# A change to a kernel

A Trainium2 kernel in raw Bass for eight cores. Each change is traced through the code before it is run; then its result is given, and at the end why.

## The inputs

From the reference program:

~~~python
kernel_name = 'mk_decoder_postln_d2_seqx_r8_21abf2'
~~~

The reference program's inputs, by name, type and shape, before any split over the cores:

~~~text
x: float32 [2, 512, 128]
ctx_768: float32 [2, 77, 96]
mask_1x1xSxS2_bk0: bool [1, 1, 512, 77]
L0_attn_ln_g: float32 [128]
L0_attn_ln_b: float32 [128]
L0_attn_Wq: float32 [128, 128]
L0_attn_bq: float32 [128]
L0_attn_Wk: float32 [128, 128]
L0_attn_bk: float32 [128]
L0_attn_Wv: float32 [128, 128]
L0_attn_bv: float32 [128]
L0_attn_Wo: float32 [128, 128]
L0_attn_bo: float32 [128]
L0_xattn_ln_gamma: float32 [128]
L0_xattn_ln_beta: float32 [128]
L0_xattn_Wq: float32 [128, 1024]
L0_xattn_Wkv: float32 [96, 2048]
L0_xattn_Wo: float32 [1024, 128]
L0_xattn_bo: float32 [128]
L0_ffn_shared_w1: float32 [512, 128]
L0_ffn_shared_b1: float32 [512]
L0_ffn_shared_w2: float32 [128, 512]
L0_ffn_shared_b2: float32 [128]
L0_ffn_router_w: float32 [8, 128]
L0_ffn_router_b: float32 [8]
L0_ffn_spec_w1: float32 [8, 512, 128]
L0_ffn_spec_b1: float32 [8, 512]
L0_ffn_spec_w2: float32 [8, 128, 512]
L0_ffn_spec_b2: float32 [8, 128]
L1_attn_ln_w: float32 [128]
L1_attn_ln_b: float32 [128]
L1_attn_Wq: float32 [128, 128]
L1_attn_Wk: float32 [128, 128]
L1_attn_Wv: float32 [128, 256]
L1_attn_Wb: float32 [128, 4]
L1_attn_o_norm_w: float32 [64]
L1_attn_Wo: float32 [256, 128]
L1_xattn_Wq: float32 [128, 128]
L1_xattn_bq: float32 [128]
L1_xattn_Wk: float32 [96, 128]
L1_xattn_bk: float32 [128]
L1_xattn_Wv: float32 [96, 128]
L1_xattn_bv: float32 [128]
L1_xattn_Wo: float32 [128, 128]
L1_xattn_bo: float32 [128]
L1_xattn_ln_gamma: float32 [128]
L1_xattn_ln_beta: float32 [128]
L1_ffn_gate_w: float32 [8, 128]
L1_ffn_expert_gate: float32 [8, 352, 128]
L1_ffn_expert_up: float32 [8, 352, 128]
L1_ffn_expert_down: float32 [8, 128, 352]
L1_ffn_shared_gate: float32 [352, 128]
L1_ffn_shared_up: float32 [352, 128]
L1_ffn_shared_down: float32 [128, 352]
~~~

## The kernel

This version passes the check below. Parts that the changes do not touch are left out, as marked.

~~~python
import numpy as np
import concourse.bass as bass
from concourse import mybir
from contextlib import ExitStack
FP = mybir.dt.float32
U32 = mybir.dt.uint32
I32 = mybir.dt.int32
U8 = mybir.dt.uint8
F16 = mybir.dt.float16
BF16 = mybir.dt.bfloat16
ALU = mybir.AluOpType
ACT = mybir.ActivationFunctionType
AX = mybir.AxisListType
CORES = 8
P = 128
B, S, D = 2, 512, 128
HT = S // P
OT = HT - 1
CTX, CD = 77, 96
XH, XD = 16, 64
XI = XH * XD
UH = XH // 2
UC = UH // 2
UNITS = 2 * HT
LAG = 3
E = 8
NE = E + 1
F0 = 512
C0 = F0 // P
# ... lines 30 to 32 left out
GH, GK, GV = 4, 32, 64
CH = 32
# ... lines 35 to 38 left out
EH = 16
EP = EH * CTX
EK = (EP + P - 1) // P
XP = XH // 2
# ... lines 43 to 52 stand in the diff
Y_HEAD = (4, 7)
MAGIC = float(0x5F3759DF)
# ... lines 55 to 62 left out
RTOT = _o
TABS = [("head8", 128), ("low_incl", CH), ("low16", CH), ("ehead", EH),
# ... lines 65 to 70 left out
TTOT = _o
def program(nc, a):
    ctx = ExitStack()
    with ctx:
        def sb(name, shape, dt=FP):
            return ctx.enter_context(nc.sbuf_tensor(name, shape, dt))
        def sem(name):
            return ctx.enter_context(nc.semaphore(name))
        ps = ctx.enter_context(nc.psum_tensor("ps", [P, 8, 512], FP))
        ident = sb("ident", [P, P])
        tabs = sb("tabs", [P, TTOT])
        cols = sb("cols", [P, len(COLS)])
        valid = sb("valid", [P, HT])
        rows = sb("rows", [P, RTOT])
        spread = sb("spread", [CTX, EK * P])
# ... lines 86 to 100 left out
        we = sb("we", [P, 2, 128])
        wekv = sb("wekv", [CD, 256])
        def tab(n):
            return tabs[:, TOFF[n][0]:TOFF[n][0] + TOFF[n][1]]
# ... lines 105 to 111 left out
        pre = sb("pre", [P, HT, D])
        bn6 = sb("bn6", [P, B * HT, 6])
        bn2 = sb("bn2", [P, B * HT, 2])
        rt = sb("rt", [P, 3, 64])
# ... lines 116 to 139 left out
        FW = GU + C1 * D
        FROOM = NE * FW
        FSLOTS = 5
        ARENA = FROOM + 8064 + FSLOTS * FW
        arena = sb("arena", [P, ARENA])
        cut = Carve(arena, 0, ARENA)
        a_oth, a_zo, a_xdT = cut(HT, D), cut(HT, D), cut(S)
        a_q, a_prod, a_th, a_o = cut(S), cut(S), cut(S), cut(S)
        a_v = a_prod
        a_end = cut.at
# ... lines 150 to 156 stand in the diff
        b_vo = cut(XK, P)
        b_pT = cut(XK, P)
        b_end = cut.at
        fw = arena[:, 0:FROOM].bitcast(F16).rearrange("p (s e f) -> p s e f", s=2, e=NE)
        cut = Carve(arena, FROOM, ARENA)
        hp = cut(2 * 2 * C0 * 512 // 2).bitcast(F16).rearrange("p (a s c n) -> p a s c n", a=2, s=2, n=512)
        cut = Carve(arena, FROOM, ARENA)
# ... lines 164 to 175 left out
        d_end = cut.at
        assert max(b_end, d_end) <= ARENA - FSLOTS * FW
        f_stage = Carve(arena, ARENA - FSLOTS * FW, ARENA)(FSLOTS, FW)
        cut = Carve(arena, max(b_end, FROOM + 4096), ARENA - FSLOTS * FW)
        xs = cut(S).bitcast(F16).rearrange("p (s n) -> p s n", s=2)
# ... lines 181 to 188 stand in the diff
        inv_back = inv_a.rearrange("p (j a m) -> p a m j", a=2, m=NM)
        d_T = wx[:, 0:3 * S].rearrange("p (w n) -> p w n", w=3)
        d_wT = wx[:, 3 * S:3 * S + P]
# ... lines 192 to 201 stand in the diff
        f_xs = flat[:, 3072:3072 + P].bitcast(F16).rearrange("p (s n) -> p s n", s=2)
        c_stage = [flat[:, 2 * F0 * k:2 * F0 * (k + 1)] for k in range(4)] + [f_stage[:, k, 0:2 * F0] for k in range(FSLOTS)]
        sems = {}
        def s(name):
            if name not in sems:
                sems[name] = sem(name)
            return sems[name]
# ... lines 209 to 236 left out
        def need(eng, *names):
            for n in names:
                if n in LATER_NAMES:
                    eng.wait_ge(s("in_later"), 16 * len(LATER))
                elif n in BEHIND_NAMES:
                    eng.wait_ge(s("in_behind"), 16 * len(BEHIND))
                else:
                    eng.wait_ge(s("in_" + n), 16)
        A, AD, X, F, G, EX, H = range(7)
# ... lines 246 to 251 left out
        def unit(u):
            o = UH * CTX * (u % 2)
            return b_s[:, u // 2 % 3, o:o + UH * CTX].rearrange("p (h k) -> p h k", k=CTX)
        def vT(p, k):
            o = XW * p + P * (k - p)
            return b_vT[:, o:o + P]
        def per_head(u, at):
            o = at + UH * (u % 6)
            return sm[:, o:o + UH]
        IN_B = 6
# ... lines 262 to 276 left out
        B_MAX, B_SUM, B_RS = 0, 208, 448
# ... lines 278 to 318 left out
        def _(pool):
# ... lines 320 to 326 stand in the diff
            def root(n, v, y, rows=P):
                pool.wait_ge(s("v_ready"), roots[0] + 1)
# ... lines 329 to 342 stand in the diff
            pool.wait_ge(s("c_acc"), NE - 1 + HT)
# ... lines 344 to 347 left out
            nc.gpsimd.memset(e_kT[:, EP:EK * P], 0.0).then_inc(s("d_zero"), 1)
            pool.wait_ge(s("d_pair"), 2)
            nc.gpsimd.tensor_tensor(k_root, k_sq, plus_half[:, 0:1].to_broadcast([P, NM]), ALU.pow).then_inc(
# ... lines 351 to 360 left out
            nc.gpsimd.tensor_tensor(wdo[:, :, :], wdo[:, :, :],
                                    col("d_on").unsqueeze(1).to_broadcast([P, 2, 128]), ALU.mult).then_inc(
                s("d_wdo"), 1)
            pool.wait_ge(s("e_side"), 1)
            nc.gpsimd.tensor_tensor(e_kT[:, 0:EP].rearrange("p (h k) -> p h k", k=CTX),
                                    e_k1[:, :].unsqueeze(1).to_broadcast([P, EH, CTX]),
                                    tab("ehead").unsqueeze(2).to_broadcast([P, EH, CTX]),
                                    ALU.mult).then_inc(s("e_kT"), 1)
# ... lines 369 to 375 stand in the diff
                nc.gpsimd.tensor_tensor(fw[:, 1, e, :], f_stage[:, e % FSLOTS, :], fw[:, 0, e, :],
                                        ALU.subtract).then_inc(s("f_split_pool"), 1)
            for e in range(BY_DVE_F, NE - 1):
                f_low_part(e)
            root(GH, rt[:, 0, 0:GH], rt[:, 2, 0:GH])
# ... lines 381 to 391 left out
        def _(act):
            def turn(use, g=None, b=None, dst=None, w=S):
                act.wait_ge(s("turned"), use + 1)
                kw = {}
                if g:
                    kw["scale"] = col(g)
                if b:
                    kw["bias"] = col(b)
                nc.scalar.activation(xT[:, 0:w] if dst is None else dst, ps[:, TURN_BANK[use], 0:w], ACT.Identity,
                                     **kw).then_inc(s("xT_ready"), 1)
            def high_c(e):
                act.wait_ge(s("in_stage%d" % e), 16)
                nc.scalar.activation(cw[:, 0, e, :], c_stage[e], ACT.Copy, scale=WS).then_inc(
                    s("c_whigh"), 1)
            def high_f(e):
                act.wait_ge(s("in_stage%d" % (len(c_stage) - FSLOTS + e % FSLOTS)), 16 * (e // FSLOTS + 2))
                nc.scalar.activation(fw[:, 0, e, :], f_stage[:, e % FSLOTS, :], ACT.Copy, scale=WS).then_inc(
                    s("f_whigh"), 1)
            def scale_f(e):
                act.wait_ge(s("f_whigh"), e + 1)
                stage = f_stage[:, e % FSLOTS, :]
                nc.scalar.activation(stage, stage, ACT.Copy, scale=WS).then_inc(s("f_scaled"), 1)
# ... lines 414 to 417 left out
            need(act, "cols")
            turn(A, "a_g", "a_b")
            turn(AD, "a_g", None, a_xdT)
            act.wait_ge(s("a_q_ps"), 1)
            nc.scalar.activation(a_q, ps[:, 0, :], ACT.Identity, bias=col("a_bq")).then_inc(s("a_q"), 1)
            act.wait_ge(s("a_gap"), 1)
# ... lines 424 to 443 stand in the diff
                    q = slice(XD * k, XD * k + XD)
                    ins = nc.scalar.activation(
                        b_vT.rearrange("p (c n) -> p c n", n=XZ)[q, 4 * g:4 * g + 4, CTX * k:CTX * k + CTX],
# ... lines 447 to 465 stand in the diff
                    ins = nc.scalar.activation(unit(u)[:, j, :], score_ps(u)[:, j // UC, j % UC, :], ACT.Exp,
# ... lines 467 to 473 stand in the diff
                t = u // 2
                if 0 <= u < UNITS:
                    for k0, k1 in ([(0, 4)] if u % 2 == 0 else [(8, XK)]):
                        act.wait_ge(s("b_turn_ps"), 3 * t + (1 if k0 == 0 else 3))
                        nc.scalar.activation(b_pT[:, k0:k1, :],
                                             ps[:, 4, 0:P * (k1 - k0)].rearrange("p (c n) -> p c n", n=P),
                                             ACT.Copy).then_inc(s("b_pT_act"), 1)
                if 1 <= i <= UNITS:
                    b_exp(i - 1)
# ... lines 483 to 490 stand in the diff
                s("c_x_high"), 1)
            act.wait_ge(s("turned"), F + 1)
            nc.scalar.activation(xs[:, 0, P * OT:S], ps[:, OWN_BANK, 0:P], ACT.Copy, scale=XS).then_inc(
                s("x_high"), 1)
            act.wait_ge(s("x_low"), 1)
            nc.scalar.activation(xT[:, 0:P * OT], ps[:, TURN_BANK[F], 0:P * OT], ACT.Copy)
            nc.scalar.activation(xT[:, P * OT:S], ps[:, OWN_BANK, 0:P], ACT.Copy).then_inc(s("xT_ready"), 1)
            need(act, "fb1")
            c_done(act, IN_B - 1)
            for g in range(NE):
                if g >= 2:
                    act.wait_ge(s("c_y"), g - 1)
                for c in range(C0 + 1):
                    if c < C0:
                        if g >= 2:
                            act.wait_ge(s("c_low"), C0 * (g - 2) + c + 1)
                        act.wait_ge(s("c_h_ps"), C0 * g + c + 1)
                        nc.scalar.activation(hid[:, g % 2, c, :], ps[:, c, :], ACT.Gelu_apprx_tanh,
                                             bias=fb1[:, g, c:c + 1], scale=1.0 / (XS * WS)).then_inc(s("c_h"), 1)
                    if c >= 1:
                        act.wait_ge(s("c_h"), C0 * g + c)
                        nc.scalar.activation(hp[:, g % 2, 0, c - 1, :], hid[:, g % 2, c - 1, :], ACT.Copy,
                                             scale=HS).then_inc(s("c_high"), 1)
# ... lines 514 to 535 left out
            nc.scalar.activation(beta.rearrange("p (b t h) -> p b t h", b=2, t=2), keys[:, :, :, GH * GK:KB], ACT.Tanh,
                                 scale=0.5).then_inc(s("d_tanh"), 1)
# ... lines 538 to 540 left out
            nc.scalar.activation(d_T[:, 0, 2 * P:S], ps[:, 6, 0:2 * P], ACT.Copy).then_inc(s("d_turn"), 1)
# ... lines 542 to 546 left out
            nc.scalar.activation(d_T[:, 2, P * OT:S], ps[:, 7, 3 * P:S], ACT.Copy).then_inc(s("d_turn"), 1)
# ... lines 548 to 552 left out
            for w in range(2):
                nc.scalar.activation(d_L.rearrange("p (h t) i -> p h t i", h=GH)[:, :, :, CH * w + HB:CH * w + CH],
                                     ps[:, 0:GH, :].rearrange("p h (t j) -> p h t j", t=HT)[:, :, :, HB:CH],
                                     ACT.Copy, scale=low_par[:, w:w + 1]).then_inc(s("d_lower"), 1)
# ... lines 557 to 560 left out
            nc.scalar.activation(d_P, ps[:, 0:GH, P * OT + 2 * CH:P * OT + 3 * CH], ACT.Copy).then_inc(s("d_pt"), 1)
            act.wait_ge(s("e_side_ps"), 1)
            nc.scalar.activation(e_k1[:, :], ps[:, 7, 256:256 + CTX], ACT.Copy).then_inc(s("e_side"), 1)
# ... lines 564 to 570 stand in the diff
            for t in range(HT):
                for h in range(GH):
                    ins = nc.scalar.activation(d_r[:, t, h, 0:GV], d_v[:, t, h, :], ACT.Copy,
                                               scale=k_root[:, GH * t + h:GH * t + h + 1])
                ins.then_inc(s("d_r"), 1)
            def first(t):
                act.wait_ge(s("d_first_ps"), t + 1)
                nc.scalar.activation(d_vb[:, t, :], ps[:, t, 0:GH * 96], ACT.Copy).then_inc(s("d_first_act"), 1)
            def taken(t):
                act.wait_ge(s("d_taken_ps"), t + 1)
                nc.scalar.activation(d_g[:, t, :], ps[:, R2_BANK[t], 0:GH * 96], ACT.Copy).then_inc(s("d_taken_act"), 1)
            def solved(t):
                act.wait_ge(s("d_uw_ps"), t + 1)
                nc.scalar.activation(d_uw[:, t].rearrange("p h w -> p (h w)"), ps[:, t, 0:GH * 96],
                                     ACT.Copy).then_inc(s("d_uw"), 1)
            def transition(n):
                act.wait_ge(s("d_mt"), n)
                nc.scalar.activation(d_m[:, n, :], ps[:, (n + 1) % 2, 384:384 + GK], ACT.Copy, scale=-1.0).then_inc(
                    s("d_m"), 1)
# ... lines 590 to 607 left out
            transition(11)
            solved(3)
            nc.scalar.activation(d_wo, ps[:, OT, 0:GH * 96].rearrange("p (h w) -> p h w", h=GH)[:, :, GV:96],
                                 ACT.Copy).then_inc(s("d_uw"), 1)
            transition(12)
# ... lines 613 to 620 stand in the diff
            for w in range(2):
                if w == 1:
# ... lines 623 to 626 left out
            nc.scalar.activation(d_oT, ps[:, 5, 0:2 * P].rearrange("p (w n) -> p w n", w=2), ACT.Copy).then_inc(
                s("d_oT"), 1)
            table(ACT.Exp)
            scale_f(8)
            turn(EX, w=P)
            act.wait_ge(s("e_qt_ps"), 1)
# ... lines 633 to 646 stand in the diff
            turn(H, w=P)
            def f_high(g):
# ... lines 649 to 651 left out
                nc.scalar.activation(f_hp[:, g % FS, 0], f_hid[:, g % FS], ACT.Copy).then_inc(s("f_high"), 1)
            for g in range(NE):
# ... lines 654 to 656 left out
                nc.scalar.activation(f_hid[:, g % FS].rearrange("p c n -> p (c n)"), ps[:, 2 + 2 * (g % 2), 0:C1 * P],
                                     ACT.Silu, scale=1.0 / (XS * WS)).then_inc(s("f_silu"), 1)
                if g == 0:
                    act.wait_ge(s("r_shift"), 1)
                    nc.scalar.activation(r_e(1), r_e(1), ACT.Tanh, scale=0.5).then_inc(s("r_tanh"), 1)
# ... lines 662 to 665 left out
        def _(dve):
            done = [0]
            def link(ins, between=None):
                done[0] += 1
                ins.then_inc(s("dve_chain"), 1)
                at = done[0]
                if between:
                    between()
                dve.wait_ge(s("dve_chain"), at)
# ... lines 675 to 696 left out
            def inv_sqrt_one(v, guard, op, n=P):
                V, half, part, w, y = (rt[0:n, 0, 32 + k:33 + k] for k in range(5))
# ... lines 699 to 783 left out
            def route_by_gap():
                at = which_ones(HT, r_l(0))
                top, half = r_top(HT), 0.5 / (WS * HS)
# ... lines 787 to 790 left out
            def route(eps, beside):
                L, Ex = r_l(1), r_e(1)
                den, total, inv, two, weight = (sm[:, o:o + n] for o, n in ((448, E), (300, 1), (308, 1), (312, 1),
                                                                         (316, 1)))
                den = den.unsqueeze(1)
# ... lines 796 to 845 left out
            nc.vector.tensor_tensor(pre[:, :, :], ps[:, 5, :].rearrange("p (t d) -> p t d", t=HT),
                                    pre[:, :, :], ALU.add).then_inc(s("a_yadd"), 1)
# ... lines 848 to 850 left out
            def split_c(e):
                c_high_done(dve, e)
                nc.vector.scalar_tensor_tensor(cw[:, 1, e, :], c_stage[e], WS, cw[:, 0, e, :], ALU.mult,
                                               ALU.subtract).then_inc(s("c_split"), 1)
            def b_add(t):
# ... lines 856 to 863 stand in the diff
                if u >= 0 and u % 2 == 1:
# ... lines 865 to 867 left out
                if i < UNITS:
                    dve.wait_ge(s("b_sc"), i + 1)
                    nc.vector.tensor_reduce(per_head(i, B_MAX).rearrange("p (b j) -> p b j", b=2), score_ps(i), AX.X,
                                            ALU.max, negate=True).then_inc(s("b_max"), 1)
                if i in BESIDE:
                    split_c(BESIDE[i])
                if 1 <= i <= UNITS:
# ... lines 875 to 880 stand in the diff
                    dve.wait_ge(s("b_yadd"), t)
                    ins = stats(pre, t - 1, t)
            link(ins)
            means(0, OT)
            apply(pre, res, root(rt[:, 2, 0:OT], nc.vector.tensor_scalar(rt[:, 0, 0:OT], bn2[:, 0:OT, 1], EPS, None,
# ... lines 886 to 896 left out
            low_x("x_high", 1, OWN_BANK, slice(P * OT, S), xs).then_inc(s("x_low"), 1)
# ... lines 898 to 908 left out
            def c_low(g):
                for c in range(C0):
                    dve.wait_ge(s("c_high"), C0 * g + c + 1)
                    nc.vector.scalar_tensor_tensor(hp[:, g % 2, 1, c, :], hid[:, g % 2, c, :], HS,
                                                   hp[:, g % 2, 0, c, :], ALU.mult,
                                                   ALU.subtract).then_inc(s("c_low"), 1)
            def split_f(e):
                dve.wait_ge(s("f_whigh"), e + 1)
                nc.vector.scalar_tensor_tensor(fw[:, 1, e, :], f_stage[:, e % FSLOTS, :], WS, fw[:, 0, e, :], ALU.mult,
# ... lines 918 to 924 stand in the diff
                                                    accum_out=K_SQ))
                nc.vector.tensor_scalar(K_SQ, K_SQ, 1e-24, None, ALU.max).then_inc(s("v_ready"), 1)
                roots[0] += 1
            def e_keys_scaled():
                dve.wait_ge(s("v_root"), roots[0])
                nc.vector.tensor_scalar(e_kv[:, 0:128], e_kv[:, 0:128], K_ROOT, None, ALU.mult).then_inc(s("e_kn"), 1)
# ... lines 931 to 1017 left out
            for sz in (2, 4, 8):
                g, step = HB // (2 * sz), 2 * sz * (CH + 1)
                parts = 2 if sz == 8 else 1
# ... lines 1021 to 1096 left out
            for h in range(GH):
                link(nc.vector.scalar_tensor_tensor(pre[:, OT, :], ps[:, Y_HEAD[h % 2], P * (h // 2):P * (h // 2) + P],
                                                    yy[:, h:h + 1], pre[:, OT, :], ALU.mult, ALU.add))
            norm_own()
            qp, vv = ps[:, 1, 0:P], rt[:, 0, 48:49]
            dve.wait_ge(s("e_qsq"), 1)
            yy = root_one(vv, 1e-24, ALU.max)
# ... lines 1104 to 1117 stand in the diff
            y = root_one(bn2[:, OT, 1:2], EPS, ALU.add)
            link(nc.vector.scalar_tensor_tensor(pre[:, OT, :], z[:, OT, :], y, res[:, OT, :], ALU.mult, ALU.add))
            norm_own()
            dve.wait_ge(s("z_ready"), TILES_BEFORE[H] + 1)
            link(nc.vector.tensor_copy(pre[:, OT, :], res[:, OT, :]))
            low_x("x_high", 2, TURN_BANK[H], slice(0, P), f_xs).then_inc(s("x_low"), 1)
# ... lines 1124 to 1148 left out
        def _(pe):
            mm = nc.tensor.matmul
            def turn(use, src, tiles=range(HT)):
                for n, t in enumerate(tiles):
                    pe.wait_ge(s("z_ready"), TILES_BEFORE[use] + n + 1)
                    ins = nc.tensor.transpose(ps[:, TURN_BANK[use], 128 * n:128 * n + 128], src[:, t, :], ident[:, :])
                ins.then_inc(s("turned"), 1)
            def keep_warm(n, bank, w=512, at=0, start=True):
                for _ in range(n):
                    mm(ps[:, bank, at:at + w], warm[:, 0:128], warm[:, 0:w], start=start, stop=True,
                       skip_group_check=not start)
# ... lines 1160 to 1177 left out
            for g in range(2):
# ... lines 1179 to 1181 left out
                ins.then_inc(s("b_fold_ps"), 1)
# ... lines 1183 to 1189 left out
            for g in range(2):
# ... lines 1191 to 1193 left out
                ins.then_inc(s("b_fold_ps"), 1)
            pe.wait_ge(s("a_th"), 1)
            for g in range(2):
                if g == 1:
                    pe.wait_ge(s("b_fold"), B_FOLD["k"] + 2)
                for c in range(4 * g, 4 * g + 4):
                    o = XI + P * c
                    ins = mm(ps[:, (4, 7)[g], CTX * (c - 4 * g):CTX * (c - 4 * g + 1)], wxkv[:, o:o + P], ctxT[:, :],
# ... lines 1202 to 1213 stand in the diff
                    pe.wait_ge(s("a_yadd"), 1)
                for k in range(4 * g, min(4 * g + 4, XK)):
                    ps_k = ps[:, (3, 5, 4)[g], P * (k - 4 * g):P * (k - 4 * g) + P]
                    pairs = [p for p in range(XP) if k in over(p)]
# ... lines 1218 to 1228 stand in the diff
                if u >= 2:
# ... lines 1230 to 1236 stand in the diff
                    bank = 2 * (u % 2) + b
                    o = UC * CTX * (2 * half + b)
                    mm(ps[:, bank, 0:UC * CTX], ident_b[:, :],
                       mask_b[:, t, :].unsqueeze(1).to_broadcast([P, UC, CTX]), start=True, stop=False,
                       skip_group_check=True)
# ... lines 1242 to 1244 left out
            def b_turn_p(t, k0, k1, bank):
                for k in range(k0, k1):
                    w = min(P, XH * CTX - P * k)
                    ins = nc.tensor.transpose(ps[0:w, bank, P * (k - k0):P * (k - k0) + P],
                                              b_s[:, t % 3, P * k:P * k + w], ident[:, :])
                ins.then_inc(s("b_turn_ps"), 1)
# ... lines 1251 to 1256 stand in the diff
                    if t >= 1:
                        pe.wait_ge(s("b_pT_act"), 2 * t)
# ... lines 1259 to 1265 left out
            def b_project(t):
                if t >= 2:
                    pe.wait_ge(s("b_yadd"), t - 1)
                for k in range(XK):
# ... lines 1270 to 1275 stand in the diff
                    w = min(P, XH * CTX - P * k)
                    ins = mm(ps[:, Y_BANK[t], 0:128], b_pT[0:w, k, :], b_vo[0:w, k, :], start=(k == 0),
# ... lines 1278 to 1310 left out
            def c_hidden(g):
# ... lines 1312 to 1314 left out
                for c in range(C0):
                    if g == 0 and c == 2:
                        logits(0, 6)
                    if g >= 1:
                        pe.wait_ge(s("c_h"), C0 * (g - 1) + c + 1)
# ... lines 1320 to 1325 left out
            def c_out(g):
                if g >= 2:
                    pe.wait_ge(s("c_acc"), g - 1)
                def part(c, t, out, first):
                    for i, (p, q) in enumerate(PASSES):
                        ins = mm(out,
                                 hp[:, g % 2, p, c, 128 * t:128 * t + 128],
                                 cw[:, q, g, F0 + D * c:F0 + D * c + D],
                                 start=(first and i == 0), stop=(c == C0 - 1 and i == 2), skip_group_check=True)
                    return ins
                if g < NE - 1:
                    for c in range(C0):
                        pe.wait_ge(s("c_low"), C0 * g + c + 1)
                        for t in range(HT):
# ... lines 1340 to 1349 stand in the diff
                    c_hidden(g)
                if g >= 1:
# ... lines 1352 to 1394 left out
            nc.tensor.transpose(ps[:, 7, 3 * P:S], d_raw[:, HT, :], ident[:, :]).then_inc(s("d_turn_ps"), 1)
# ... lines 1396 to 1409 left out
            keep_warm(W[19], 3)
            nc.tensor.transpose(ps[:, 7, 256:256 + CTX], e_kv[:, 0:128], ident[0:CTX, 0:CTX]).then_inc(
                s("e_side_ps"), 1)
            pe.wait_ge(s("d_vsilu"), 1)
            for n, (k0, k1) in enumerate(VG):
# ... lines 1415 to 1422 stand in the diff
            pe.wait_ge(s("d_lower"), 2)
            def in_pairs(out, left, right, heads, start, stop):
                for h in heads:
                    for c in range(CT // 2):
                        q = slice(2 * CH * c, 2 * CH * c + 2 * CH)
                        ins = mm(out[q, 96 * h:96 * h + 96], left(h)[q, :], right[q, 96 * h:96 * h + 96],
                                 start=start(h), stop=stop, tile_position=(2 * CH * c, 2 * CH * c),
                                 skip_group_check=True)
# ... lines 1431 to 1456 left out
            def d_new(n):
                t, c = divmod(n, CT)
                q, o = slice(CH * c, CH * c + CH), GV * (n // len(SB))
                for h in range(GH):
                    ins = mm(ps[GK * h:GK * h + GK, SB[n % len(SB)], o:o + GV], d_kq[q, t, h, :], d_uw[q, t, h, 0:GV],
                             start=(n < len(SB)), stop=(n == 0), tile_position=(CH * c, GK * h),
                             skip_group_check=True)
                return ins
            def transition(n):
                t, c = divmod(n, CT)
                q = slice(CH * c, CH * c + CH)
                for h in range(GH):
                    ins = mm(ps[GK * h:GK * h + GK, (n + 1) % 2, 384:384 + GK], d_uw[q, t, h, GV:96],
                             d_kq[q, t, h, :], start=True, stop=True, tile_position=(CH * c, GK * h))
                ins.then_inc(s("d_mt"), 1)
            def d_against_state(n):
                c = n - CT * OT
                for w, side in enumerate((d_wT[:, CH * c:CH * c + CH], d_T[:, 2, CH * n:CH * n + CH])):
                    for h in range(GH):
                        k = slice(GK * h, GK * h + GK)
                        ins = mm(ps[CH * c:CH * c + CH, h, GV * w:GV * w + GV], side[k, :], d_S[k, n, :],
                                 start=(w == 0), stop=(w == 0), tile_position=(GK * h, CH * c),
                                 skip_group_check=True)
# ... lines 1480 to 1559 left out
            for h in range(GH):
                for c in range(CT):
                    q = slice(CH * c, CH * c + CH)
                    ins = mm(ps[q, h, GV:2 * GV], d_P[q, h, :], d_uw[q, OT, h, 0:GV], start=False, stop=True,
                             tile_position=(CH * c, CH * c), skip_group_check=True)
# ... lines 1565 to 1582 left out
            turn(EX, res, (OT,))
            pe.wait_ge(s("xT_ready"), EX + 1)
            mm(ps[:, 1, 0:P], xT[:, 0:P], we[:, 0, :], start=False, stop=True).then_inc(s("e_qt_ps"), 1)
            keep_warm(W[12], 6)
            pe.wait_ge(s("e_qs"), 1)
# ... lines 1588 to 1611 stand in the diff
            def f_hidden(g):
# ... lines 1613 to 1645 left out
def tables():
# ... lines 1647 to 1657 left out
    vm = (r[:, None] // CTX == h[None, :]) & (r[:, None] < EP)
    t["vmask"] = vm.reshape(EK, P, 144).transpose(1, 0, 2).reshape(P, EK * 144)
    tabs = np.concatenate([np.asarray(t[n], np.float32) for n, _ in TABS], 1)
    spread = (np.arange(CTX)[:, None] == r[None, :] % CTX) & (r[None, :] < EP)
    return tabs, spread.astype(np.float32)
def kernel(**inputs):
# ... lines 1664 to 1666 left out
    tabs, spread = tables()
# ... lines 1668 to 1702 left out
    for core in range(CORES):
        b, own = divmod(core, HT)
        after = P * (own + 1)
# ... lines 1706 to 1719 left out
~~~

## The check

Each version is built for the chip and then run in the instruction-level simulator with its race detector on. The run must end, and the outputs must be finite and agree with the reference within bounds. A version can fail by a data race, a semaphore race, a deadlock, NaN or inf, wrong values, a read of memory that it has not written, or a refusal by the build. The simulator fills memory that was never written with NaN and refuses most reads of bytes that still belong to an earlier tile. The race detector takes semaphore waits and drains, with what follows from them, as order. Queue order serves between TensorE's matmuls and transposes, except in the row-tile case below; on another engine it does not order a compute instruction's write after an earlier compute instruction's read, whatever the distance. It also counts as data races, when nothing orders them, two engines on one PSUM bank and 32-partition quadrant, reads included; two matmuls from different row tiles of one tiling mode into one bank and quadrant; and two Pool instructions in which different Q7 cores both read or both write the same 16 partitions, the cores being counted from each operand's start partition. A wait on an engine's compute instruction covers its earlier compute instructions. Most reads of SBUF or PSUM bytes last written under another tensor's name are refused, padding included.

## Change 1, to the kernel above

~~~diff
--- before.py
+++ after.py
@@ -43,10 +43,10 @@
 XK = (XH * CTX + P - 1) // P
 XW = 3 * P
 XZ = XW + 2 * CTX - P
-B_FOLD = {"k": 0, "qT": 2, "vT": 4, "z": 6, "vo": 9}
+B_FOLD = {"k": 0, "qT": 2, "vT": 4, "z": 6, "vo": 10}
 KQ = HT + 1
 KB = GH * GK + GH
-W = (28, 2, 4, 14, 8, 22, 4, 1, 19, 3, 3, 12, 8, 3, 17, 3, 0, 5, 2, 0, 3, 2, 4, 4, 3)
+W = (19, 2, 4, 5, 3, 18, 4, 1, 19, 3, 3, 12, 8, 3, 17, 3, 0, 5, 2, 0, 3, 2, 4, 3, 3, 6)
 XS, WS, HS = 2.0 ** 10, 2.0 ** 6, 2.0 ** 4
 PASSES = ((0, 0), (0, 1), (1, 0))
 X_PASSES = ((0, 0), (1, 0), (0, 1))
@@ -150,7 +150,7 @@
         cut = Carve(arena, 0, ARENA)
         b_s = cut(3, XH * CTX)
         assert cut.at >= a_end
-        b_kT = cut(XP, 2, CTX)
+        b_kT = cut(XP, CTX)
         b_qT = cut(XP, P)
         b_z = cut(XP * 2 * CTX)
         b_vT = cut(XP * XZ)
@@ -181,8 +181,8 @@
         flat = hid[:, :, :, :].rearrange("p a c n -> p (a c n)")
         cut = Carve(cwf, 0, NE * 2 * F0)
         d_m, d_X = cut(NC, GK), cut(NM, 2 * CH)
-        e_kT, e_vb, e_pT = cut(EK * P), cut(EK, 144), cut(EK, P)
-        e_qs, e_q, e_o, e_oT = cut(D), cut(P), cut(D), cut(P)
+        e_kT, e_vb, e_pT = cut(EK * P), cut(EK, P), cut(EK, P)
+        e_qs, e_q, e_den, e_oT = cut(D), cut(P), cut(P), cut(P)
         INV_A, INV_X, INV_T = (wx, 2048), (wx, 3072), (cwf, NE * 2 * F0 - 256)
         assert cut.at <= INV_T[1]
         inv_a, inv_x = wx[:, 2048:2048 + HB * CH], wx[:, 3072:3072 + HB * CH]
@@ -192,10 +192,12 @@
         d_g = flat[:, 0:HT * GH * 96].rearrange("p (t n) -> p t n", t=HT)
         d_L = flat[:, 2048:2048 + 2 * NM * CH].rearrange("p (m j) -> p m j", j=2 * CH)
         d_oT = wx[:, 3 * S + P:3 * S + 3 * P].rearrange("p (w n) -> p w n", w=2)
-        e_kv = sb("e_kv", [CTX, 272])
+        e_kv = sb("e_kv", [CTX, 256])
         e_k1 = sb("e_k1", [P, CTX])
         e_sq = sb("e_sq", [CTX, 128])
         VG = [(k, min(k + 3, EK)) for k in range(0, EK, 3)]
+        E_PLACE = {0: (3, 0), 3: (4, 0), 5: (5, 0), 8: (6, 0), 1: (0, 0), 6: (1, 0), 9: (2, 0), 2: (0, 1), 7: (1, 1), 4: (2, 1)}
+        E_POS = {k: n for n, k in enumerate((0, 3, 5, 8, 1, 2, 6, 7, 9, 4))}
         FS = 4
         f_hid = flat[:, 0:FS * C1 * P].rearrange("p (a c n) -> p a c n", a=FS, c=C1)
         f_hp = flat[:, FS * C1 * P:2 * FS * C1 * P].bitcast(F16).rearrange("p (a s c n) -> p a s c n", a=FS, s=2, c=C1)
@@ -320,7 +322,6 @@
             nc.gpsimd.memset(wscale[:, :], WS).then_inc(s("w_scale"), 1)
             nc.gpsimd.memset(minus_half[:, :], -0.5).then_inc(s("w_scale"), 1)
             nc.gpsimd.memset(plus_half[:, :], 0.5).then_inc(s("w_scale"), 1)
-            nc.gpsimd.memset(b_kT, 0.0).then_inc(s("b_zero"), 1)
             nc.gpsimd.memset(b_vT, 0.0).then_inc(s("b_zero"), 1)
             pool.wait_ge(s("w_scale"), 3)
             roots = [0]
@@ -329,14 +330,16 @@
                 roots[0] += 1
                 nc.gpsimd.tensor_tensor(y, v, minus_half[0:rows, 0:1].to_broadcast([rows, n]), ALU.pow).then_inc(
                     s("v_root"), 1)
-            def weigh(u):
+            def weigh(u, n=UH):
                 pool.wait_ge(s("b_rs"), u + 1)
-                nc.gpsimd.tensor_tensor(unit(u), unit(u), per_head(u, B_RS).unsqueeze(2).to_broadcast([P, UH, CTX]),
+                nc.gpsimd.tensor_tensor(unit(u)[:, 0:n, :], unit(u)[:, 0:n, :],
+                                        per_head(u, B_RS)[:, 0:n].unsqueeze(2).to_broadcast([P, n, CTX]),
                                         ALU.mult).then_inc(s("b_prob"), 1)
             for at in range(2):
                 root(HT, rt[:, 0, HT * at:HT * at + HT], rt[:, 2, HT * at:HT * at + HT])
-            for u in range(UNITS):
+            for u in range(UNITS - 1):
                 weigh(u)
+            weigh(UNITS - 1, UH // 2)
             root(OT, rt[:, 0, 0:OT], rt[:, 2, 0:OT])
             root(1, V_ONE, Y_ONE)
             root(1, K_SQ, K_ROOT, CTX)
@@ -369,7 +372,7 @@
             vm = tab("vmask").rearrange("p (k n) -> p k n", k=EK)
             for n, (k0, k1) in enumerate(VG):
                 pool.wait_ge(s("e_side"), n + 2)
-                nc.gpsimd.tensor_tensor(e_vb[:, k0:k1, :], e_vb[:, k0:k1, :], vm[:, k0:k1, :],
+                nc.gpsimd.tensor_tensor(e_vb[:, k0:k1, :], e_vb[:, k0:k1, :], vm[:, k0:k1, 0:P],
                                         ALU.mult).then_inc(s("e_vb"), 1)
             def f_low_part(e):
                 pool.wait_ge(s("f_scaled"), e - BY_DVE_F + 1)
@@ -424,20 +427,19 @@
             nc.scalar.activation(a_th, ps[:, 4, :], ACT.Tanh, scale=0.5 * 8.0 ** -0.5).then_inc(s("a_th"), 1)
             act.wait_ge(s("a_v_ps"), 1)
             nc.scalar.activation(a_v, ps[:, 3, :], ACT.Identity, bias=col("a_bv")).then_inc(s("a_v"), 1)
-            act.wait_ge(s("b_zero"), 2)
+            act.wait_ge(s("b_zero"), 1)
             for g in range(2):
                 act.wait_ge(s("b_fold_ps"), B_FOLD["k"] + g + 1)
                 for k in range(2):
                     q = slice(XD * k, XD * k + XD)
                     ins = nc.scalar.activation(
-                        b_kT[q, 4 * g:4 * g + 4, k, :],
+                        b_kT[q, 4 * g:4 * g + 4, :],
                         ps[q, 6 + g, 0:4 * CTX].rearrange("p (c n) -> p c n", c=4), ACT.Copy)
                 ins.then_inc(s("b_fold"), 1)
             for g in range(2):
                 act.wait_ge(s("b_fold_ps"), B_FOLD["qT"] + g + 1)
                 nc.scalar.activation(b_qT[:, 4 * g:4 * g + 4, :], ps[:, g, :].rearrange("p (c n) -> p c n", c=4),
                                      ACT.Copy).then_inc(s("b_fold"), 1)
-            high_c(0)
             for g in range(2):
                 act.wait_ge(s("b_fold_ps"), B_FOLD["vT"] + g + 1)
                 for k in range(2):
@@ -447,19 +449,19 @@
                         ps[q, (4, 7)[g], 0:4 * CTX].rearrange("p (c n) -> p c n", c=4), ACT.Copy)
                 ins.then_inc(s("b_fold"), 1)
             def b_keys(g):
-                n = 2 * CTX * min(3, XP - 3 * g)
-                o = 6 * CTX * g
                 act.wait_ge(s("b_fold_ps"), B_FOLD["z"] + g + 1)
-                nc.scalar.activation(b_z[:, o:o + n], ps[:, g, 0:n], ACT.Copy, scale=XD ** -0.5).then_inc(s("b_fold"), 1)
+                half, k = divmod(g, 2)
+                nc.scalar.activation(b_z.rearrange("p (c k n) -> p c k n", k=2, n=CTX)[:, 4 * half:4 * half + 4, k, :],
+                                     ps[:, half + 2 * k, 0:4 * CTX].rearrange("p (c n) -> p c n", n=CTX), ACT.Copy,
+                                     scale=XD ** -0.5).then_inc(s("b_fold"), 1)
             def b_out_values(g):
                 n = min(4, XK - 4 * g)
                 act.wait_ge(s("b_fold_ps"), B_FOLD["vo"] + g + 1)
                 nc.scalar.activation(b_vo[:, 4 * g:4 * g + n, :],
                                      ps[:, (3, 5, 4)[g], 0:P * n].rearrange("p (c n) -> p c n", c=n),
                                      ACT.Copy).then_inc(s("b_fold"), 1)
-            for g in range(3):
+            for g in range(4):
                 b_keys(g)
-            b_out_values(0)
             def b_exp(u):
                 act.wait_ge(s("b_max"), u + 1)
                 for j in range(UH):
@@ -467,7 +469,8 @@
                                                bias=per_head(u, B_MAX)[:, j:j + 1])
                 ins.then_inc(s("b_exp"), 1)
             turn(X, "x_g", "x_b")
-            for e in range(1, 3):
+            b_out_values(0)
+            for e in range(2):
                 high_c(e)
             for i in range(NI):
                 u = i - LAG
@@ -483,8 +486,8 @@
                 if i == 1:
                     for g in (1, 2):
                         b_out_values(g)
-                if 1 <= i < NE - 2:
-                    high_c(i + 2)
+                if 1 <= i < NE - 1:
+                    high_c(i + 1)
             table(ACT.Gelu_apprx_tanh)
             act.wait_ge(s("c_turned"), 1)
             nc.scalar.activation(xs[:, 0, 0:P * OT], ps[:, TURN_BANK[F], 0:P * OT], ACT.Copy, scale=XS).then_inc(
@@ -564,7 +567,7 @@
             for n, (k0, k1) in enumerate(VG):
                 act.wait_ge(s("e_side_ps"), n + 2)
                 nc.scalar.activation(e_vb[:, k0:k1, :],
-                                     ps[:, 4 + n % 2, 0:144 * (k1 - k0)].rearrange("p (k n) -> p k n", n=144),
+                                     ps[:, 4 + n % 2, 0:P * (k1 - k0)].rearrange("p (k n) -> p k n", n=P),
                                      ACT.Copy).then_inc(s("e_side"), 1)
             act.wait_ge(s("d_root"), 1)
             act.wait_ge(s("d_vsilu"), 1)
@@ -613,8 +616,8 @@
             transition(13)
             act.wait_ge(s("d_wT_ps"), 1)
             nc.scalar.activation(d_wT, ps[:, OT, 0:P], ACT.Copy).then_inc(s("d_wT"), 1)
+            transition(14)
             high_f(7)
-            transition(14)
             scale_f(7)
             high_f(8)
             act.wait_ge(s("d_o_ps"), 1)
@@ -633,14 +636,12 @@
             nc.scalar.activation(z[:, 0, :], ps[:, 1, 0:P], ACT.Square, accum_out=rt[:, 0, 48:49]).then_inc(s("e_qsq"), 1)
             act.wait_ge(s("e_q_ps"), 1)
             nc.scalar.activation(e_q, ps[:, 2, 0:P], ACT.Copy).then_inc(s("e_q"), 1)
-            for k in range(0, EK, 4):
-                w = min(4, EK - k)
-                act.wait_ge(s("e_sc"), k // 4 + 1)
-                nc.scalar.activation(e_pT[:, k:k + w, :].rearrange("p k n -> p (k n)"), ps[:, 3 + k // 4, 0:P * w],
-                                     ACT.Exp).then_inc(s("e_exp"), 1)
+            act.wait_ge(s("e_sc"), 1)
+            nc.scalar.activation(e_pT[:, 0:4, :], ps[:, 3:7, 0:P], ACT.Exp).then_inc(s("e_exp"), 1)
+            act.wait_ge(s("e_sc"), 2)
+            nc.scalar.activation(e_pT[:, 4:EK, :].rearrange("p (b k) n -> p b (k n)", b=3), ps[:, 0:3, 0:2 * P],
+                                 ACT.Exp).then_inc(s("e_exp"), 1)
             table(ACT.Silu)
-            act.wait_ge(s("e_oT_ps"), 1)
-            nc.scalar.activation(e_oT, ps[:, 7, 0:P], ACT.Copy).then_inc(s("e_oT"), 1)
             act.wait_ge(s("turned"), H + 1)
             nc.scalar.activation(f_xs[:, 0, :], ps[:, TURN_BANK[H], 0:P], ACT.Copy, scale=XS).then_inc(s("x_high"), 1)
             act.wait_ge(s("x_low"), 2)
@@ -856,8 +857,7 @@
                 dve.wait_ge(s("b_y"), t + 1)
                 nc.vector.tensor_tensor(pre[:, t, :], ps[:, Y_BANK[t], 0:128], pre[:, t, :], ALU.add).then_inc(
                     s("b_yadd"), 1)
-            split_c(0)
-            BESIDE = {0: 1, 1: 2, 3: 3, 5: 4, 7: 5}
+            BESIDE = {0: 0, 1: 1, 3: 2, 4: 3, 5: 4}
             for i in range(NI):
                 u = i - LAG
                 t = u // 2
@@ -875,6 +875,13 @@
                     dve.wait_ge(s("b_exp"), i)
                     link(nc.vector.tensor_reduce(per_head(i - 1, B_SUM), unit(i - 1), AX.X, ALU.add))
                     nc.vector.reciprocal(per_head(i - 1, B_RS), per_head(i - 1, B_SUM)).then_inc(s("b_rs"), 1)
+                if i == UNITS:
+                    dve.wait_ge(s("b_rs"), UNITS)
+                    q = slice(UH // 2, UH)
+                    nc.vector.tensor_tensor(unit(UNITS - 1)[:, q, :], unit(UNITS - 1)[:, q, :],
+                                            per_head(UNITS - 1, B_RS)[:, q].unsqueeze(2).to_broadcast([P, UH // 2, CTX]),
+                                            ALU.mult).then_inc(s("b_prob_dve"), 1)
+                    split_c(IN_B - 1)
                 if u >= 2 and u % 2 == 0:
                     b_add(t - 1)
                 if u >= 2 and u % 2 == 1:
@@ -918,7 +925,6 @@
                                                ALU.subtract).then_inc(s("f_split"), 1)
             def e_keys():
                 o = ROFF["e_bk"][0]
-                nc.vector.memset(e_kv[:, 256:272], 1.0)
                 dve.wait_ge(s("e_kv_ps"), 1)
                 link(nc.vector.tensor_tensor(e_kv[:, 0:256], ps[0:CTX, 7, 0:256], rows[0:CTX, o:o + 256], ALU.add))
                 link(nc.vector.scalar_tensor_tensor(e_sq[:, :], e_kv[:, 0:128], 1.0, e_kv[:, 0:128], ALU.mult, ALU.mult,
@@ -1104,14 +1110,12 @@
             nc.vector.tensor_scalar(e_qs, qp, yy, (D // EH) ** -0.5, ALU.mult, ALU.mult).then_inc(s("e_qs"), 1)
             nc.vector.tensor_tensor(pre[:, OT, :], qp, row("e_bo"), ALU.add).then_inc(s("e_base"), 1)
             link(nc.vector.tensor_tensor(res[:, OT, :], res[:, OT, :], row("e_b"), ALU.add))
+            dve.wait_ge(s("e_sum"), 1)
+            link(nc.vector.reciprocal(e_den, ps[:, 3, 0:P]))
             dve.wait_ge(s("e_pv"), 1)
-            den = rt[:, 0, 16:32]
-            link(nc.vector.reciprocal(den, ps[:, 6, 128:144]))
-            nc.vector.tensor_tensor(e_o.rearrange("p (h d) -> p h d", h=EH),
-                                    ps[:, 6, 0:128].rearrange("p (h d) -> p h d", h=EH),
-                                    den.unsqueeze(2).to_broadcast([P, EH, D // EH]), ALU.mult).then_inc(s("e_o"), 1)
+            nc.vector.tensor_tensor(e_oT, ps[:, 7, 0:P], e_den, ALU.mult).then_inc(s("e_oT"), 1)
             dve.wait_ge(s("e_y"), 1)
-            y = ps[:, 2, 256:384]
+            y = ps[:, 4, 0:P]
             link(nc.vector.bn_stats(bn6[:, OT, :], y))
             means(OT, HT)
             nc.vector.scalar_tensor_tensor(z[:, OT, :], y, bn2[:, OT, 0:1], row("e_g"), ALU.subtract, ALU.mult)
@@ -1202,12 +1206,14 @@
                              start=True, stop=True)
                 ins.then_inc(s("b_fold_ps"), 1)
             pe.wait_ge(s("b_fold"), B_FOLD["qT"] + 2)
-            for g in range(3):
-                for p in range(3 * g, min(3 * g + 3, XP)):
-                    o = 2 * CTX * (p - 3 * g)
-                    ins = mm(ps[:, g, o:o + 2 * CTX], b_qT[:, p, :], b_kT[:, p, :, :].rearrange("p a k -> p (a k)"),
-                             start=True, stop=True)
-                ins.then_inc(s("b_fold_ps"), 1)
+            for g in range(2):
+                for p in range(4 * g, 4 * g + 4):
+                    for k in range(2):
+                        q, o = slice(XD * k, XD * k + XD), CTX * (p - 4 * g)
+                        ins = mm(ps[:, g + 2 * k, o:o + CTX], b_qT[q, p, :], b_kT[q, p, :], start=True, stop=True,
+                                 tile_position=(XD * k, 0))
+                        if p == 4 * g + 3:
+                            ins.then_inc(s("b_fold_ps"), 1)
             def b_out_values(g):
                 pe.wait_ge(s("b_fold"), B_FOLD["vT"] + 2)
                 if g == 1:
@@ -1218,11 +1224,10 @@
                     for p in pairs:
                         ins = mm(ps_k, vT(p, k), wxo[:, p, :], start=(p == pairs[0]), stop=(p == pairs[-1]))
                 ins.then_inc(s("b_fold_ps"), 1)
+            turn(X, z)
             need(pe, "wxo")
+            pe.wait_ge(s("b_fold"), B_FOLD["z"] + 4)
             b_out_values(0)
-            keep_warm(W[1], 6)
-            turn(X, z)
-            keep_warm(W[2], 7)
             pe.wait_ge(s("xT_ready"), X + 1)
             def b_scores(u):
                 t, half = divmod(u, 2)
@@ -1230,7 +1235,7 @@
                     pe.wait_ge(s("b_exp"), u - 1)
                 if u == 0:
                     pe.wait_ge(s("b_mask"), 1)
-                    pe.wait_ge(s("b_fold"), B_FOLD["z"] + 3)
+                    pe.wait_ge(s("b_fold"), B_FOLD["z"] + 4)
                 if u == 1:
                     pe.wait_ge(s("b_fold"), B_FOLD["vo"] + 1)
                 for b in range(2):
@@ -1251,6 +1256,8 @@
             def b_turn_unit(u):
                 t = u // 2
                 pe.wait_ge(s("b_prob"), u + 1)
+                if u == UNITS - 1:
+                    pe.wait_ge(s("b_prob_dve"), 1)
                 if u == 0:
                     pe.wait_ge(s("b_fold"), B_FOLD["vo"] + 3)
                 if u % 2 == 0:
@@ -1270,6 +1277,9 @@
                     if k == 0:
                         pe.wait_ge(s("b_pT_act"), 2 * t + 1)
                     if k == 4:
+                        if t == OT - 1:
+                            pe.wait_ge(s("b_exp"), UNITS - 1)
+                            keep_warm(W[25], 0)
                         pe.wait_ge(s("b_pT_dve"), t + 1)
                     if k == 8:
                         pe.wait_ge(s("b_pT_act"), 2 * t + 2)
@@ -1340,10 +1350,15 @@
                             ins = part(c, t, ps[:, 4 + g % 2, 128 * t:128 * t + 128], t == 0 and c == 0)
                     ins.then_inc(s("c_y"), 1)
                 else:
+                    for c in range(2):
+                        pe.wait_ge(s("c_low"), C0 * g + c + 1)
+                        for t in range(HT):
+                            pe.wait_ge(s("c_h"), C0 * g + t + 1)
+                            part(c, t, ps[:, t, 0:P], c == 0)
                     pe.wait_ge(s("c_low"), C0 * g + C0)
                     for t in range(HT):
-                        for c in range(C0):
-                            ins = part(c, t, ps[:, t, 0:P], c == 0)
+                        for c in range(2, C0):
+                            ins = part(c, t, ps[:, t, 0:P], False)
                         ins.then_inc(s("c_y"), 1)
             for g in range(NE + 1):
                 if g < NE:
@@ -1415,8 +1430,8 @@
                 if n >= 2:
                     pe.wait_ge(s("e_side"), n)
                 for k in range(k0, k1):
-                    ins = mm(ps[:, 4 + n % 2, 144 * (k - k0):144 * (k - k0) + 144],
-                             spread[:, 128 * k:128 * k + 128], e_kv[:, 128:272], start=True, stop=True)
+                    ins = mm(ps[:, 4 + n % 2, P * (k - k0):P * (k - k0) + P],
+                             spread[:, 128 * k:128 * k + 128], e_kv[:, 128:256], start=True, stop=True)
                 ins.then_inc(s("e_side_ps"), 1)
             keep_warm(W[8], 6)
             pe.wait_ge(s("d_pt"), 1)
@@ -1588,24 +1603,44 @@
             nc.tensor.transpose(ps[:, 2, 0:P], e_qs, ident[:, :]).then_inc(s("e_q_ps"), 1)
             pe.wait_ge(s("e_kT"), 1)
             pe.wait_ge(s("e_q"), 1)
-            for k in range(EK):
-                ins = mm(ps[:, 3 + k // 4, 128 * (k % 4):128 * (k % 4) + 128], e_kT[:, 128 * k:128 * k + 128], e_q,
-                         start=True, stop=True)
-                if k % 4 == 3 or k == EK - 1:
-                    ins.then_inc(s("e_sc"), 1)
+            def e_scores(k, rows, size):
+                bank, at = E_PLACE[k]
+                q = slice(rows, rows + size)
+                return mm(ps[:, bank, P * at:P * at + P], e_kT[q, P * k:P * k + P], e_q[q, :], start=True, stop=True,
+                          tile_position=(rows, 0))
+            for g, k in enumerate((0, 3, 5, 8)):
+                ins = e_scores(k, 32 * g, 32)
+            ins.then_inc(s("e_sc"), 1)
             pe.wait_ge(s("e_base"), 1)
-            mm(ps[:, 2, 256:384], ident[:, :], pre[:, OT, :], start=True, stop=False)
+            e_scores(1, 0, 32)
+            e_scores(6, 64, 32)
+            e_scores(9, 96, 32)
+            e_scores(2, 0, 64)
+            e_scores(7, 64, 64)
+            e_scores(4, 0, 128).then_inc(s("e_sc"), 1)
             pe.wait_ge(s("e_vb"), len(VG))
-            for k in range(EK):
-                if k % 4 == 0:
-                    pe.wait_ge(s("e_exp"), k // 4 + 1)
-                w = min(128, EP - 128 * k)
-                ins = mm(ps[:, 6, 0:144], e_pT[0:w, k, :], e_vb[0:w, k, :], start=(k == 0), stop=(k == EK - 1))
-            ins.then_inc(s("e_pv"), 1)
-            pe.wait_ge(s("e_o"), 1)
-            nc.tensor.transpose(ps[:, 7, 0:P], e_o, ident[:, :]).then_inc(s("e_oT_ps"), 1)
+            need(pe, "tabs")
+            masks = tab("vmask").rearrange("p (k n) -> p k n", k=EK)
+            def by_groups(out, values, parts, start, stop=False):
+                for g, k in parts:
+                    q = slice(32 * g, 32 * g + 32)
+                    ins = mm(out[q, :], values[:, k, q], e_pT[:, E_POS[k], :], start=start, stop=stop,
+                             tile_position=(0, 32 * g), skip_group_check=True)
+                return ins
+            FIRST, SECOND, THIRD = ((0, 0), (1, 3), (2, 5), (3, 8)), ((2, 4), (0, 1), (1, 2), (2, 6), (3, 7)), (
+                (0, 2), (1, 4), (2, 7), (3, 9))
+            sums, values = ps[:, 3, 0:P], ps[:, 7, 0:P]
+            pe.wait_ge(s("e_exp"), 1)
+            by_groups(sums, masks, FIRST, True)
+            by_groups(values, e_vb, FIRST, True)
+            pe.wait_ge(s("e_exp"), 2)
+            by_groups(sums, masks, SECOND, False)
+            by_groups(sums, masks, THIRD, False, True).then_inc(s("e_sum"), 1)
+            by_groups(values, e_vb, SECOND, False)
+            by_groups(values, e_vb, THIRD, False, True).then_inc(s("e_pv"), 1)
+            mm(ps[:, 4, 0:P], ident[:, :], pre[:, OT, :], start=True, stop=False)
             pe.wait_ge(s("e_oT"), 1)
-            mm(ps[:, 2, 256:384], e_oT, we[:, 1, :], start=False, stop=True).then_inc(s("e_y"), 1)
+            mm(ps[:, 4, 0:P], e_oT, we[:, 1, :], start=False, stop=True).then_inc(s("e_y"), 1)
             keep_warm(W[14], 6)
             turn(H, res, (OT,))
             keep_warm(W[15], 6)
~~~

### Trace

1. Hunks in order.
- `B_FOLD["vo"]` goes 9→10; `W` gains index 25.
- `b_kT` becomes `[XP, CTX]`; `e_vb` is 128 wide; `e_den` replaces `e_o`; `e_kv` is 256 wide; `E_PLACE` and `E_POS` are new.
- Pool: the `b_kT` memset goes, and the last `weigh` takes half of unit 7. The `vm` slice is cut to 128.
- ACT: `b_zero` wait is 1, `b_kT` writes are compact, there are four `b_keys`, `b_out_values(0)` follows `turn(X)`, and `high_c` moves. `e_vb` is evacuated at 128, `transition(14)` precedes `high_f(7)`, the two exps are new, and the `e_oT` copy goes.
- DVE: `BESIDE` changes, half of unit 7 moves here, and `e_den`/`e_oT` are new; y is in bank 4.
- PE: row-tiled z, `turn(X)` moved, `b_prob_dve` wait, `keep_warm(W[25],0)`, last `c_out` reordered, row-tiled `e_scores`, column-tiled sums and values.

2. Fold counts. PE increments `b_fold_ps` k 2, qT 2, vT 2 (6 so far), z 4 (10), then vo. In z the increment sits at `p == 4 * g + 3` for each k, so the order is (g0,k0),(g0,k1),(g1,k0),(g1,k1) in banks 0,2,1,3. ACT's `half, k = divmod(g, 2)` reads `half + 2 * k` = 0,2,1,3. These match. `b_out_values(0)` waits 11, and the eleventh increment is its own. ACT's `b_fold` reaches 10 after `b_keys(3)`, which PE awaits.

3. Does z hit a bank still being read? Bank 3 held a_v; ACT reads it before the k and qT folds, and PE waits `B_FOLD["qT"] + 2`. Banks 0 and 1 held qT, covered by the same wait. Bank 2 was already a z bank before the change. Row tile 0 writes only banks 0,1 and row tile 64 only 2,3, so no bank sees two row tiles. `b_z` index `c*2*CTX + k*CTX` equals the old layout.

4. `b_kT` without zeros: PE reads only `b_kT[q, p, :]` for both halves, all eight p, and ACT writes exactly those. The b_vT memset now gives the sole `b_zero` increment, matching the wait of 1. Later buffers move down 616 floats but stay after `b_s`.

5. `turn(X, z)` now runs before the vT wait inside `b_out_values(0)`. Could its bank be 4 or 7, which ACT may be reading? The `TURN_BANK` line is left out. The old code ran `keep_warm(W[2],7)` directly after this turn and before `xT_ready`, so the bank was not 7. For bank 4 no printed line decides; bank 5 is covered by `a_yadd` ahead of z on DVE, and bank 6 by the k folds. This stays an unseen residue.

6. Deadlock over the new order? ACT does b_keys 0..3, waits `turned`, and PE's turn needs only z from DVE. Then PE waits for 10, already reachable, and feeds `b_out_values(0)`. No cycle.

7. Splits. ACT runs `high_c` 0,1, then `high_c(i+1)` for i=1..7: 2..8. DVE splits 0 (i=0), 1 (i=1), 2 (i=3), 3 (i=4), 4 (i=5), 5 (i=8). For 4, `high_c(4)` is at ACT i=3; for 5, at i=4. The order 0..5 is preserved, with six in total.

8. Unit 7. At DVE i=8, `b_rs` becomes 8 and DVE waits for it. Pool multiplies heads 0..3 and DVE heads 4..7, disjoint bytes. PE's `b_turn_unit(7)` waits `b_prob` 8 and `b_prob_dve` 1. Chunks of unit 6 cover columns 0..511, below unit 7's start at 616. Closed on both sides.

9. `keep_warm(W[25],0)` in `b_project(2)` waits `b_exp` 7, so unit 6's exp, and before it its max, have left bank 0. Unit 7 sits in banks 2,3. Unit 5 is turned only at i=8, after scores 6 and 7, so the wait can be met.

10. Last `c_out`, g=8: part c=0 into bank t waits `c_h` 32+t+1, which is the Gelu of bank t. c=0 starts, c=1..3 accumulate, and stop comes at c=3. Between the two loops no other write to banks 0..3 is issued. `c_y` still increments once per t.

11. `e_scores` rows: a head has 8 channels and 77 keys. k0 has heads 0–1, channels 0–15; k1 8–31; k2 24–39; k3 32–55; k4 48–71; k5 64–79; k6 72–95; k7 88–111; k8 104–119; k9 112–127. The calls use (0,32),(0,32),(0,64),(32,32),(0,128),(64,32),(64,32),(64,64),(96,32),(96,32). All cover their channels.

12. Banks. First wave: 3,4,5,6, one row tile each. Second: bank 0 has k1 (32 rows) and k2 (64 rows); bank 1 k6 and k7; bank 2 k9 and k4. Each pair is of different tiling modes, at separate columns. A second start clears bits, not data, as the Trainium skill's PSUM page says. Bank 1 was read by ACT's Square and DVE; PE waits `e_base`, which follows `e_qsq`. Bank 2 is covered by `e_q`. Bank 6 was just written by `keep_warm(W[12], 6)`, a full-array matmul of another mode on the same queue.

13. Exp. Banks 3..6 go to e_pT 0..3 = k 0,3,5,8. Banks 0..2 with two columns go to 4..9 = 1,2,6,7,9,4. `E_POS` agrees. The k9 padding comes from the zero memset of `e_kT[:, EP:EK * P]`, so exp gives 1, finite, and its mask is 0. The `e_sc` increment on the last matmul covers the earlier ones: matmuls complete in program order, by the skill's TensorE page.

14. Groups: 0 gets k0,1,2; 1 gets 3,2,4; 2 gets 5,4,6,7; 3 gets 8,7,9. This is complete. Each quadrant gets one start, in FIRST, and the zero region is per quadrant, so no group clears another. Sums write bank 3 after `e_exp` 1 while ACT reads banks 0..2. Masks come from `tabs` after `need(pe, "tabs")`; the sum per channel repeats the head's denominator, given the table used before for masking values. The filling of that table is not printed.

15. DVE reads bank 3 after `e_sum` while PE writes 7 and 4. It then reads bank 7 after `e_pv`, with one PSUM input plus `e_den`, linked. PE waits `e_oT` before using it. `e_oT` is [channel, query], what the removed transpose produced. y in bank 4: start, then accumulate, `e_y`; ACT's read of bank 4 ended at `e_exp` 1. Later bank 4 users follow `z_ready`, after DVE's y reads.

16. `e_kv` at 256: the spread matmul reads 128:256, written by the bias add. Three chunks of 128 give 384 columns, under 512. `transition(14)` earlier depends on `d_mt` only, not on `high_f(7)`.

17. Weighing: no fault is met on the printed lines. The riskiest new access is the reuse of banks 0..2 for scores, closed by `pe.wait_ge(s("e_base"), 1)` and, for bank 2, by the wait for `e_q`; the moved `turn(X, z)` carries a small unseen risk. The forecast is a pass.

Verdict before the run: it passes the check (chance of passing: 83 in 100).

### Result

The version passed the check. It also gave the right result on a Trainium2 chip.

## Why change 1 passed

A near version failed with a data race:

~~~text
PsumBankConflict: PSUM bank conflict (core 0): PE WRITE(ps) and the earlier Activation READ(ps) both use PSUM bank 2, partitions 0-31, and nothing orders them: the earlier instruction is Activation instruction #184 and engine PE is only synchronized with Activation instructions through #183.
Prior Instruction I-550 : ACT Activation wait:S[c_h_ps]>=35 out=[dt.float32@hid_set+1024:[[4096, 128], [1, 512]]] in=[dt.float32@ps_set+1024:[[4096, 128], [1, 512]], dt.float32@fb1_set+34:[[36, 128], [1, 1]], 0.0000152587890625, 0] func=ActivationFunctionType.Gelu_apprx_tanh  update:S[c_h]++1
[cut]
~~~

From that version to this one:

~~~diff
--- before.py
+++ after.py
@@ -1354,4 +1354,5 @@
                         pe.wait_ge(s("c_low"), C0 * g + c + 1)
                         for t in range(HT):
+                            pe.wait_ge(s("c_h"), C0 * g + t + 1)
                             part(c, t, ps[:, t, 0:P], c == 0)
                     pe.wait_ge(s("c_low"), C0 * g + C0)
~~~

In the last group, g = 8, `part(c, t, ps[:, t, 0:P], c == 0)` now starts output sums in banks 0 to 3, the same banks that ACT's Gelu reads as `ps[:, c, :]`. The wait before them is only `c_low` 33 for c = 0. ACT issues the copy for chunk 0 after the Gelu of chunk 1, so `c_low` 33 covers the Gelus of chunks 0 and 1, in banks 0 and 1, but not those of banks 2 and 3.

The near version's message shows this. The unordered read waits `c_h_ps` >= 35, takes bias `fb1_set+34` (8·4+2) and reads `ps_set+1024`, bank 2. It is instruction #184, while PE is synchronized only through #183. The message as printed does not give the operands of the PE write, but the code leaves only the c = 0, t = 2 matmuls: the c = 1 matmuls wait for `c_low` 34, which already covers the Gelu of bank 2.

The added `pe.wait_ge(s("c_h"), C0 * g + t + 1)` asks for 35 at t = 2, the very count that this Gelu's `S[c_h]++1` supplies, and 36 at t = 3. The kernel before the change was protected by waiting for `c_low` 36 before any output matmul.

The check's statement and the message make any two engines on one bank and quadrant a conflict unless ordered. The Trainium skill's PSUM page describes the same collision on the chip. The near version on a chip: not run.

The trace in hindsight. Step 10 decided the real hazard: it gives `c_h` 32+t+1 and ties it to the Gelu of bank t, so 35 protects bank 2.

Step 14 is false in "The filling of that table is not printed": the formula `(r[:, None] // CTX == h[None, :]) & (r[:, None] < EP)` and the assignment to `t["vmask"]` are printed; the definitions of `r` and `h` are not.

Step 5 rested on the unprinted `TURN_BANK`, step 8 on the unprinted turn ranges, and step 9 on the unprinted `Y_BANK` and loop lines. The pass settles, for the checker, the doubts over `turn(X, z)` and the mask values. The chip run gave right values.

To carry over. When output matmuls that reuse PSUM banks are moved ahead of a full-group wait, check for each bank that the remaining wait covers the other engine's last read of it. Here `c_low` 33 covered banks 0 and 1 but not 2 and 3.
